# Per-tile completion semaphores for the first activation load, with the later batch loads recounted

A Trainium2 kernel in raw Bass, reviewed for correctness before it was run.

## The reference

~~~python
import numpy as np
import jax
import jax.numpy as jnp
def _softmax(x, axis=-1):
    return jax.nn.softmax(x, axis=axis)
def _gelu(x):
    return jax.nn.gelu(x, approximate=True)
def _silu(x):
    return jax.nn.silu(x)
def _sigmoid(x):
    return jax.nn.sigmoid(x)
def _layernorm(x, axis=-1, eps=1e-05):
    m = jnp.mean(x, axis=axis, keepdims=True)
    v = jnp.var(x, axis=axis, keepdims=True)
    return (x - m) / jnp.sqrt(v + eps)
def _scatter_add(tgt, idx, src, axis=0):
    return tgt.at[idx].add(src)
def _segment_sum(src, seg, n):
    return jax.ops.segment_sum(src, seg, n)
kernel_name = 'mk_sandwich_d1_jaxref_r4_ffcc90'
def setup_inputs(seed: int=0):
    np.random.seed(seed)
    _w = jnp.asarray
    def _L0_attn_setup():
        import jax, jax.numpy as jnp
        import numpy as np
        DIM = 512
        N_HEADS = 32
        N_KV_HEADS = 8
        HEAD_DIM = 64
        REPEATS = N_HEADS // N_KV_HEADS
        SLIDING_WINDOW = 256
        EPS = 1e-06
        B, T = (2, 512)
        def _alibi_slopes(n):
            r = 2.0 ** (-8.0 / n)
            return jnp.asarray([r ** i for i in range(n)], dtype=jnp.float32)
        def _rms_norm(x, w, eps):
            var = jnp.mean(x * x, axis=-1, keepdims=True)
            return x * jax.lax.rsqrt(var + eps) * w
        key = jax.random.key(seed)
        ks = jax.random.split(key, 6)
        s = 0.02
        return {'x': jax.random.normal(ks[0], (B, T, DIM), jnp.float32), 'wq': jax.random.normal(ks[1], (N_HEADS * HEAD_DIM, DIM), jnp.float32) * s, 'wk': jax.random.normal(ks[2], (N_KV_HEADS * HEAD_DIM, DIM), jnp.float32) * s, 'wv': jax.random.normal(ks[3], (N_KV_HEADS * HEAD_DIM, DIM), jnp.float32) * s, 'wo': jax.random.normal(ks[4], (DIM, N_HEADS * HEAD_DIM), jnp.float32) * s, 'q_norm_w': jnp.ones((N_HEADS * HEAD_DIM,), jnp.float32), 'k_norm_w': jnp.ones((N_KV_HEADS * HEAD_DIM,), jnp.float32)}
    _L0_attn_in = _L0_attn_setup()
    def _L0_ffn_setup():
        import jax, jax.numpy as jnp
        import numpy as np
        HIDDEN = 512
        INTER = 1408
        B, S = (2, 512)
        def _ternary(key, shape):
            return jax.random.randint(key, shape, -1, 2).astype(jnp.float32)
        key = jax.random.key(seed)
        ks = jax.random.split(key, 7)
        x = jax.random.normal(ks[0], (B, S, HIDDEN), dtype=jnp.float32)
        gate_w = _ternary(ks[1], (INTER, HIDDEN))
        up_w = _ternary(ks[2], (INTER, HIDDEN))
        down_w = _ternary(ks[3], (HIDDEN, INTER))
        gate_s = jax.random.uniform(ks[4], (INTER,), minval=0.01, maxval=0.1, dtype=jnp.float32)
        up_s = jax.random.uniform(ks[5], (INTER,), minval=0.01, maxval=0.1, dtype=jnp.float32)
        down_s = jax.random.uniform(ks[6], (HIDDEN,), minval=0.01, maxval=0.1, dtype=jnp.float32)
        return {'x': x, 'gate_w': gate_w, 'up_w': up_w, 'down_w': down_w, 'gate_s': gate_s, 'up_s': up_s, 'down_s': down_s}
    _L0_ffn_in = _L0_ffn_setup()
    _d = {'L0_attn_x': _L0_attn_in['x'], 'L0_attn_wq': _L0_attn_in['wq'], 'L0_attn_wk': _L0_attn_in['wk'], 'L0_attn_wv': _L0_attn_in['wv'], 'L0_attn_wo': _L0_attn_in['wo'], 'L0_attn_q_norm_w': _L0_attn_in['q_norm_w'], 'L0_attn_k_norm_w': _L0_attn_in['k_norm_w'], 'L0_ffn_gate_w': _L0_ffn_in['gate_w'], 'L0_ffn_up_w': _L0_ffn_in['up_w'], 'L0_ffn_down_w': _L0_ffn_in['down_w'], 'L0_ffn_gate_s': _L0_ffn_in['gate_s'], 'L0_ffn_up_s': _L0_ffn_in['up_s'], 'L0_ffn_down_s': _L0_ffn_in['down_s']}
    _x0 = _d['L0_attn_x']
    _d['L0_attn_x'] = jax.random.normal(jax.random.fold_in(jax.random.key(seed), 1), (4, 512, 512), dtype=_x0.dtype)
    del _x0
    return _d
def reference(L0_attn_x, L0_attn_wq, L0_attn_wk, L0_attn_wv, L0_attn_wo, L0_attn_q_norm_w, L0_attn_k_norm_w, L0_ffn_gate_w, L0_ffn_up_w, L0_ffn_down_w, L0_ffn_gate_s, L0_ffn_up_s, L0_ffn_down_s):
    def _L0_attn_ref(x, wq, wk, wv, wo, q_norm_w, k_norm_w):
        import jax, jax.numpy as jnp
        import numpy as np
        DIM = 512
        N_HEADS = 32
        N_KV_HEADS = 8
        HEAD_DIM = 64
        REPEATS = N_HEADS // N_KV_HEADS
        SLIDING_WINDOW = 256
        EPS = 1e-06
        B, T = (2, 512)
        def _alibi_slopes(n):
            r = 2.0 ** (-8.0 / n)
            return jnp.asarray([r ** i for i in range(n)], dtype=jnp.float32)
        def _rms_norm(x, w, eps):
            var = jnp.mean(x * x, axis=-1, keepdims=True)
            return x * jax.lax.rsqrt(var + eps) * w
        bsz, seqlen, _ = x.shape
        xq = _rms_norm(x @ wq.T, q_norm_w, EPS)
        xk = _rms_norm(x @ wk.T, k_norm_w, EPS)
        xv = x @ wv.T
        xq = xq.reshape(bsz, seqlen, N_HEADS, HEAD_DIM).transpose(0, 2, 1, 3)
        xk = xk.reshape(bsz, seqlen, N_KV_HEADS, HEAD_DIM).transpose(0, 2, 1, 3)
        xv = xv.reshape(bsz, seqlen, N_KV_HEADS, HEAD_DIM).transpose(0, 2, 1, 3)
        xk = jnp.repeat(xk, REPEATS, axis=1)
        xv = jnp.repeat(xv, REPEATS, axis=1)
        pos = jnp.arange(seqlen)
        dist = pos[None, :] - pos[:, None]
        slopes = _alibi_slopes(N_HEADS)
        alibi = slopes[:, None, None] * dist.astype(jnp.float32)
        allowed = (dist <= 0) & (dist >= -SLIDING_WINDOW)
        bias = jnp.where(allowed[None], alibi, -jnp.inf)
        scale = 1.0 / jnp.sqrt(jnp.asarray(HEAD_DIM, jnp.float32))
        scores = jnp.einsum('bhtd,bhsd->bhts', xq, xk) * scale + bias[None]
        attn = jax.nn.softmax(scores, axis=-1)
        out = jnp.einsum('bhts,bhsd->bhtd', attn, xv)
        out = out.transpose(0, 2, 1, 3).reshape(bsz, seqlen, N_HEADS * HEAD_DIM)
        return out @ wo.T
    def _L0_ffn_ref(x, gate_w, up_w, down_w, gate_s, up_s, down_s):
        import jax, jax.numpy as jnp
        import numpy as np
        HIDDEN = 512
        INTER = 1408
        B, S = (2, 512)
        def _ternary(key, shape):
            return jax.random.randint(key, shape, -1, 2).astype(jnp.float32)
        b, s, h = x.shape
        xf = x.reshape(b * s, h)
        g = jnp.einsum('th,ih->ti', xf, gate_w) * gate_s
        u = jnp.einsum('th,ih->ti', xf, up_w) * up_s
        hdn = jax.nn.silu(g) * u
        out = jnp.einsum('ti,hi->th', hdn, down_w) * down_s
        return out.reshape(b, s, -1)
    x = L0_attn_x
    x = x + _layernorm(_L0_attn_ref(_layernorm(x, axis=-1), L0_attn_wq, L0_attn_wk, L0_attn_wv, L0_attn_wo, L0_attn_q_norm_w, L0_attn_k_norm_w), axis=-1)
    x = x + _layernorm(_L0_ffn_ref(_layernorm(x, axis=-1), L0_ffn_gate_w, L0_ffn_up_w, L0_ffn_down_w, L0_ffn_gate_s, L0_ffn_up_s, L0_ffn_down_s), axis=-1)
    return x
_drawn_inputs = setup_inputs
def setup_inputs(seed=0):
    import zlib
    import numpy as np
    out = dict(_drawn_inputs(seed))
    spreads = {'L0_attn_q_norm_w': (1.0, 0.2), 'L0_attn_k_norm_w': (1.0, 0.2)}
    factors = {}
    for name, (base, spread) in spreads.items():
        noise = np.random.default_rng([zlib.crc32(name.encode()), seed]).standard_normal(out[name].shape)
        drawn = base * np.exp(spread * noise) if base else spread * noise
        out[name] = jnp.asarray(drawn.astype(out[name].dtype))
    for name, factor in factors.items():
        out[name] = (out[name] * factor).astype(out[name].dtype)
    return out
~~~

## The kernel before

This version failed with a semaphore race:

~~~text
SemaphoreRace: DVE (I-5112) waits for semaphore $101 x_loaded >= 16, which can be met by SP (I-52) (incremented it to 16) and also by SP (I-55) (incremented it to 64): on hardware the wait may pass after either.
~~~

Parts that the change does not touch are left out, as marked.

~~~python
from contextlib import ExitStack
import concourse.bass as bass
import numpy as np
from concourse import mybir
F32 = mybir.dt.float32
F32R = mybir.dt.float32r
F16 = mybir.dt.float16
ACT = mybir.ActivationFunctionType
ALU = mybir.AluOpType
P = 128
B, T, D = 4, 512, 512
H, G, HD = 32, 8, 64
REP = H // G
WINDOW = 256
INTER = 1408
KC = D // P
TT = T // P
QC, KVC = H * HD // P, G * HD // P
WQKV = (H + 2 * G) * HD
NB = WINDOW // P + 1
WIN = NB * P
IC = INTER // P
RMS_EPS, LN_EPS = 1e-6, 1e-5
BIG = 1e30
VSCALE = 1024.0
NGEMM = QC + KVC + TT
NSQ = QC + KVC - 2
TAIL_BANKS = (6, 4)
QK_RING = 4
LATE = 6
WBLOCKS = WQKV // T
WEIGHTS_DUE = (1, 5, 9, 13, QC + 2)
UNITS = 2 * TT * REP
LAG = TT + 1
STEP = 6
START = 2
LAGS = {"split": 3, "scores": 0, "transpose": 2, "exps": 0, "invert_sums": 1, "weigh": 4, "take": 5}
OF_FOUR_HEADS = ("invert_sums", "take")
DRAIN = max(LAGS.values())
RING = 4
PIECE = 3
DMA = 16
RATIO = 2.0 ** (-8.0 / H)
TINY = 1e-30
CONSTANTS = 6
# ... lines 46 to 59 left out
SCHEDULE = projection_schedule()
PIECES = feed_forward_pieces()
# ... lines 62 to 88 left out
def sandwich_layer(nc, x, wqT, wkT, wvT, woT, q_norm, k_norm, gateT, upT, downT, gate_s, up_s, down_s, out):
    x_t = x.rearrange("b (i p) d -> b p i d", p=P)
    out_t = out.rearrange("b (i p) d -> b p i d", p=P)
    x_flat = x.rearrange("b (i p) d -> (b i) p d", p=P)
    q_scr = nc.dram_tensor("q_scr", [B * H, HD, 2, T], F32, kind="Internal").ap()
    k_scr = nc.dram_tensor("k_scr", [B * G, HD, 2, T], F32, kind="Internal").ap()
    v_scr = nc.dram_tensor("v_scr", [B * G, P, TT, 2 * HD], F16, kind="Internal").ap()
    o_scr = nc.dram_tensor("o_scr", [B * TT, TT, P, 2 * REP * HD], F32, kind="Internal").ap()
    vn_scr = nc.dram_tensor("vn_scr", [P, G * HD], F32, kind="Internal").ap()
    z_scr = nc.dram_tensor("z_scr", [B * TT, P, D], F32, kind="Internal").ap()
    with ExitStack() as ctx:
        def sb(scope, name, shape, dt=F32):
            return scope.enter_context(nc.sbuf_tensor(name, shape, dt))
        def sem(name):
            return ctx.enter_context(nc.semaphore(name))
        def sems(names):
            return [sem(name) for name in names.split()]
        bank = [ctx.enter_context(nc.psum_tensor(f"bank{i}", [P, 512], F32)) for i in range(8)]
        ident = sb(ctx, "ident", [P, P])
        ones = sb(ctx, "ones", [P, P])
        stats = sb(ctx, "stats", [P, TT, 6])
        moments = sb(ctx, "moments", [P, TT, 2])
        var_eps = sb(ctx, "var_eps", [P, TT])
        rstd = sb(ctx, "rstd", [P, TT])
        minus_half = sb(ctx, "minus_half", [P, TT])
        eps_rms = sb(ctx, "eps_rms", [P, 1])
        eps_tiny = sb(ctx, "eps_tiny", [P, 1])
        warm = sb(ctx, "warm", [P, 1])
        dist = sb(ctx, "dist", [P, WIN])
        slopes = sb(ctx, "slopes", [P, H + 4 * REP])
        with ExitStack() as s1:
            w_hi = sb(s1, "w_hi", [P, WBLOCKS, KC, T], F32R)
            w_lo = sb(s1, "w_lo", [P, WBLOCKS, KC, T], F32R)
            xT_hi = sb(s1, "xT_hi", [P, KC, T], F32R)
            xT_lo = sb(s1, "xT_lo", [P, KC, T], F32R)
            x_in = sb(s1, "x_in", [P, TT, D])
            raw = sb(s1, "raw", [P, QC + KVC, T])
            square = sb(s1, "square", [P, 2, T])
            sum_sq = sb(s1, "sum_sq", [P, 2, T])
            inv_rms = sb(s1, "inv_rms", [P, 2, T])
            v_out = sb(s1, "v_out", [P, G, TT, 2, HD], F16)
            qn_raw = sb(s1, "qn_raw", [P, QC])
            norm_w = sb(s1, "norm_w", [P, QC + KVC])
            with ExitStack() as before_norms:
                w_stage = sb(before_norms, "w_stage", [P, 2, KC, T])
            qk = sb(s1, "qk", [P, QK_RING, 2, T], F32R)
        with ExitStack() as s2:
            q_st = sb(s2, "q_st", [P, 2, REP, T], F32R)
            k_st = sb(s2, "k_st", [P, 2, 2, T], F32R)
            v_st = sb(s2, "v_st", [P, 2, TT, 2 * HD], F16)
            bias = sb(s2, "bias", [P, 2, REP, WIN])
            v_norm = sb(s2, "v_norm", [P, G + 2, HD])
            u_sb = sb(s2, "u_sb", [P, RING, WIN])
            low = sb(s2, "low", [P, RING])
            p_sb = sb(s2, "p_sb", [P, RING, WIN])
            pT_hi = sb(s2, "pT_hi", [P, RING, WIN], F16)
            pT_lo = sb(s2, "pT_lo", [P, RING, WIN], F16)
            p_sum = sb(s2, "p_sum", [P, TT, REP])
            inv_sum = sb(s2, "inv_sum", [P, 2, REP])
            sb(s2, "spare", [P, REP * HD])
            o_raw = sb(s2, "o_raw", [P, 2, REP, HD])
            o_mid = sb(s2, "o_mid", [P, REP, HD])
            o_out = sb(s2, "o_out", [P, TT, REP, HD])
            wo_stage = sb(s2, "wo_stage", [P, TT, D])
            wo_hi = sb(s2, "wo_hi", [P, QC, D], F32R)
            wo_lo = sb(s2, "wo_lo", [P, QC, D], F32R)
            o_in = sb(s2, "o_in", [P, TT, 2 * REP * HD])
            oT_hi = sb(s2, "oT_hi", [P, 2, 4, P], F32R)
            oT_lo = sb(s2, "oT_lo", [P, 2, 4, P], F32R)
            x_res = sb(s2, "x_res", [P, D])
            y_n = sb(s2, "y_n", [P, D])
            z_out = sb(s2, "z_out", [P, D])
        with ExitStack() as s4:
            f_stage = sb(s4, "f_stage", [P, 2, KC * PIECE * P])
            gu = [sb(s4, "gu0", [P, 2, KC, 2, PIECE * P], F32R)]
            dn = [sb(s4, "dn0", [P, 2, PIECE, D], F32R)]
            gate_sc = sb(s4, "gate_sc", [P, IC])
            up_sc = sb(s4, "up_sc", [P, IC])
            down_sc = sb(s4, "down_sc", [P, D])
            zT_hi = sb(s4, "zT_hi", [P, KC, T], F32R)
            zT_lo = sb(s4, "zT_lo", [P, KC, T], F32R)
            z_in = sb(s4, "z_in", [P, TT, D])
            lo_counts = sb(s4, "lo_counts", [P, len(PIECES)])
            lo_count = sb(s4, "lo_count", [P, 1])
            lo_total = sb(s4, "lo_total", [1, 1])
            silu = sb(s4, "silu", [P, T])
            hid = sb(s4, "hid", [P, T])
            h_hi = sb(s4, "h_hi", [P, 2, T], F32R)
            h_lo = sb(s4, "h_lo", [P, 2, T], F32R)
            for at in range(PIECE, IC, PIECE):
                size = min(PIECE, IC - at)
                gu.append(sb(s4, f"gu{at // PIECE}", [P, 2, KC, 2, size * P], F32R))
                dn.append(sb(s4, f"dn{at // PIECE}", [P, 2, size, D], F32R))
            y_s = sb(s4, "y_s", [P, TT, D])
            z_res = sb(s4, "z_res", [P, TT, D])
        const_ready, x_loaded, norm_loaded, norm_ready, vn_stored = sems(
            "const_ready x_loaded norm_loaded norm_ready vn_stored")
        w_loaded = sems("w_loaded0 w_loaded1")
        w_hi_ready, w_ready, v_squared, v_norm_psum, v_norm_ready, v_inv_ready, v_scaled = sems(
            "w_hi_ready w_ready v_squared v_norm_psum v_norm_ready v_inv_ready v_scaled")
        ln_stats, ln_moments, ln_var, ln_rstd, ln_done = sems("ln_stats ln_moments ln_var ln_rstd ln_done")
        xT_psum, xT_hi_ready, xT_ready, gemm_done = sems("xT_psum xT_hi_ready xT_ready gemm_done")
        raw_ready, sq_ready, acc_ready, ssq_psum, root_ready, inv_ready = sems(
            "raw_ready sq_ready acc_ready ssq_psum root_ready inv_ready")
        scaled, qk_hi_ready, qk_ready, v_hi_ready, v_ready = sems("scaled qk_hi_ready qk_ready v_hi_ready v_ready")
        qk_stored, v_stored = sems("qk_stored0 qk_stored1 qk_stored2 qk_stored3"), sem("v_stored")
        held = sem("held")
        heads_loaded, v_loaded, o_stored, wo_loaded = sems("heads_loaded0 heads_loaded1"), sems("v_loaded0 v_loaded1"), sems("o_stored0 o_stored1 o_stored2 o_stored3"), sem("wo_loaded")
        dist_ready, bias_ready, vn_loaded = sems("dist_ready bias_ready vn_loaded")
        s_psum, u_ready, p_ready, pT_psum, pT_hi_ready, pT_ready, pv_done = sems(
            "s_psum u_ready p_ready pT_psum pT_hi_ready pT_ready pv_done")
        inv_sum_ready, o_raw_ready, o_mid_ready, o_ready = sems(
            "inv_sum_ready o_raw_ready o_mid_ready o_ready")
        wo_hi_ready, wo_ready, tile_loaded, res1_loaded, oT_psum, oT_hi_ready, oT_ready, oT_used = sems(
            "wo_hi_ready wo_ready tile_loaded res1_loaded oT_psum oT_hi_ready oT_ready oT_used")
        y_stats, y_moments, y_var, y_rstd, y_normed, z_ready, z_stored = sems(
            "y_stats y_moments y_var y_rstd y_normed z_ready z_stored")
        lo_ready, lo_counted, lo_summed = sems("lo_ready lo_counted lo_summed")
        f_loaded = sems("f_loaded0 f_loaded1")
        f_hi_ready, f_ready, scales_loaded, z_loaded, z_stats, z_moments, z_var, z_rstd, z_normed = sems(
            "f_hi_ready f_ready scales_loaded z_loaded z_stats z_moments z_var z_rstd z_normed")
        zT_psum, zT_hi_ready, zT_ready, gu_psum, silu_ready, hid_ready, h_hi_ready, h_ready = sems(
            "zT_psum zT_hi_ready zT_ready gu_psum silu_ready hid_ready h_hi_ready h_ready")
        down_done, ys_ready, f_stats, f_moments, f_var, f_rstd, f_normed, f_sum, res_loaded, out_stored = sems(
            "down_done ys_ready f_stats f_moments f_var f_rstd f_normed f_sum res_loaded out_stored")
        def piece(j):
            kind, at, size = PIECES[j]
            if kind == "down":
                src = f_stage[:, j % 2, 0:size * D].rearrange("p (c d) -> p c d", c=size)
                return (src, *(dn[at // PIECE][:, part] for part in range(2)))
            src = f_stage[:, j % 2, 0:KC * P * size].rearrange("p (k n) -> p k n", k=KC)
            g = ("gate", "up").index(kind)
            return (src, *(gu[at // PIECE][:, part, :, g] for part in range(2)))
        block = ctx.enter_context(nc.Block())
        def hold(eng):
            eng.sem_inc(held, 1)
        @block.sync
        def _(sp):
            w_src = [wqT[:, T * j:T * j + T] for j in range(H * HD // T)] + [wkT, wvT]
            def load_weights(j):
                at_least(sp, w_ready, j - 1)
                sp.dma_start(w_stage[:, j % 2], w_src[j].rearrange("(k p) n -> p k n", p=P)).then_inc(w_loaded[j % 2], DMA)
            for i in range(TT):
                sp.dma_start(x_in[:, i], x_t[0, :, i]).then_inc(x_loaded, DMA)
            load_weights(0)
            sp.dma_start(qn_raw[:], q_norm).then_inc(norm_loaded, DMA)
            sp.dma_start(norm_w[:, QC:], k_norm).then_inc(norm_loaded, DMA)
            for j in range(1, WBLOCKS):
                load_weights(j)
            def project(b, last=False):
                if not last:
                    sp.wait_ge(xT_psum, KC * b + KC)
                    sp.dma_start(x_in[:], x_t[bass.ds(b + 1, 1)].rearrange("a p i d -> p (a i) d")).then_inc(x_loaded, DMA)
                for kind, n in SCHEDULE:
                    if kind == "gemm" and n == QC + 1 and isinstance(b, int) and b == 0:
                        sp.wait_ge(v_norm_ready, 1)
                        sp.dma_start(vn_scr, raw[:, QC + KVC - 1]).then_inc(vn_stored, DMA)
                    if kind == "gemm" and n == NGEMM - 1:
                        sp.wait_ge(v_ready, TT * b + TT)
                        sp.dma_start(v_scr[bass.ds(b * G, G)].rearrange("g p i n -> p g (i n)"),
                                     v_out[:].rearrange("p g i t d -> p g (i t d)")).then_inc(v_stored, DMA)
                    if kind == "root" and n == 0 and last:
                        stage1_stored(b)
                        sp.wait_ge(vn_stored, DMA)
                        sp.wait_ge(gemm_done, NGEMM * b + QC)
                        load_heads(0, 0)
                        load_heads(0, 1)
                    if kind == "norm":
                        store_qk(b, n)
                    if kind == "late norm" and not (isinstance(b, int) and b == 0):
                        store_qk(b - 1, n)
            def store_qk(b, f):
                sp.wait_ge(qk_ready, (QC + KVC) * b + f + 1)
                scr, head = (q_scr, b * H + 2 * f) if f < QC else (k_scr, b * G + 2 * (f - QC))
                sp.dma_start(scr[bass.ds(head, 2)].rearrange("h d t n -> (h d) t n"),
                             qk[:, f % QK_RING].bitcast(F32)).then_inc(qk_stored[f % QK_RING], DMA)
            def stage1_stored(batches):
                for s in range(QK_RING):
                    sp.wait_ge(qk_stored[s], qk_stores(batches, 0))
                sp.wait_ge(v_stored, DMA * batches)
            def load_heads(n, s):
                at_least(sp, pv_done, UNITS * (n - 1) + UNITS // 2 * (s + 1))
                g = 2 * n + s
                for copy in range(2):
                    sp.dma_start(k_st[copy:P:2, s].bitcast(F32),
                                 k_scr[bass.ds(g, 1)].rearrange("a d t n -> (a d) t n")).then_inc(heads_loaded[s], DMA)
                sp.dma_start(q_st[:, s].bitcast(F32),
                             q_scr[bass.ds(g * REP, REP)].rearrange("h d t n -> (d t) h n")).then_inc(heads_loaded[s], DMA)
                sp.dma_start(v_st[:, s],
                             v_scr[bass.ds(g, 1)].rearrange("a p i n -> (a p) i n")).then_inc(v_loaded[s], DMA)
            project(0)
            with sp.Fori(1, B - 1) as b:
                project(b)
            project(B - 1, last=True)
            def store_o(n, s, tiles):
                for i in tiles:
                    sp.wait_ge(o_ready, 2 * TT * n + TT * s + i + 1)
                    sp.dma_start(o_scr[bass.ds(n, 1), i, :, s * REP * HD:(s + 1) * REP * HD].rearrange("a p c -> (a p) c"),
                                 o_out[:, i].rearrange("p r d -> p (r d)")).then_inc(o_stored[i], DMA)
            def load_o(b, i):
                at_least(sp, oT_psum, 4 * (TT * b + i))
                sp.dma_start(o_in[:], o_scr[bass.ds(b * TT, TT), bass.ds(i, 1)].rearrange("g a p c -> p (g a) c")).then_inc(tile_loaded, DMA)
            def load_residual(t):
                at_least(sp, z_ready, t)
                sp.dma_start(x_res[:], x_flat[bass.ds(t, 1)].rearrange("a p d -> (a p) d")).then_inc(res1_loaded, DMA)
            def store_z(t):
                sp.wait_ge(z_ready, t + 1)
                sp.dma_start(z_scr[bass.ds(t, 1)].rearrange("a p d -> (a p) d"), z_out[:]).then_inc(z_stored, DMA)
            def load_wo(group):
                at_least(sp, wo_ready, TT * group)
                hold(sp)
                sp.dma_start(wo_stage[:], woT.rearrange("(g c p) d -> g p c d", g=QC // TT, p=P)[bass.ds(group, 1)]
                             .rearrange("a p c d -> p (a c) d")).then_inc(wo_loaded, DMA)
            def attend(n, tile=None, wo=False):
                load_heads(n, 0)
                store_o(n - 1, 0, [TT - 1])
                if tile is not None:
                    for i in range(TT):
                        sp.wait_ge(o_stored[i], DMA * (2 * n - 1))
                    hold(sp)
                    load_o(*tile)
                store_o(n - 1, 1, range(TT - 1))
                load_heads(n, 1)
                store_o(n - 1, 1, [TT - 1])
                if wo:
                    load_wo(n - 1)
                store_o(n, 0, [0])
                if tile is not None:
                    t = TT * tile[0] + tile[1]
                    if not isinstance(t, int):
                        store_z(t - 1)
                    load_residual(t)
                store_o(n, 0, range(1, TT - 1))
            sp.wait_ge(gemm_done, NGEMM * B)
            sp.dma_start(v_norm[:, 0:G].rearrange("p g d -> p (g d)"), vn_scr).then_inc(vn_loaded, DMA)
            sp.dma_start(v_norm[:, G:G + 2].rearrange("p g d -> p (g d)"), vn_scr[:, 0:2 * HD]).then_inc(vn_loaded, DMA)
# ... lines 325 to 388 left out
        def _(pool):
# ... lines 390 to 397 left out
            def inverse_root(count, var_ready, value, done):
                pool.wait_ge(var_ready, value)
                nc.gpsimd.tensor_tensor(out=rstd[:, 0:count], in0=var_eps[:, 0:count], in1=minus_half[:, 0:count],
                                        op=ALU.pow).then_inc(done, 1)
            inverse_root(TT, ln_var, 1, ln_rstd)
            nc.gpsimd.iota(dist[:], pattern=[[-1, WIN]], base=WINDOW, channel_multiplier=1,
                           allow_small_or_imprecise_dtypes=True).then_inc(dist_ready, 1)
# ... lines 405 to 413 left out
            with pool.Fori(1, B) as b:
                inverse_root(TT, ln_var, b + 1, ln_rstd)
            def make_bias(n, q, s):
                at_least(pool, u_ready, UNITS * (n - 1) + UNITS // 2 * (s + 1))
# ... lines 418 to 505 left out
        def _(act):
# ... lines 507 to 518 left out
            def round_weights(j):
                act.wait_ge(w_loaded[j % 2], DMA * (j // 2 + 1))
                if j == WBLOCKS - 1:
                    act.wait_ge(v_scaled, 1)
                nc.scalar.activation(w_hi[:, j], w_stage[:, j % 2], ACT.Copy).then_inc(w_hi_ready, 1)
            def square_v():
                act.wait_ge(w_loaded[1], DMA * WBLOCKS // 2)
                for kc in range(KC):
                    nc.scalar.activation(raw[:, QC + kc], w_stage[:, 1, kc], ACT.Square).then_inc(v_squared, 1)
# ... lines 528 to 582 left out
                project(b)
            project(B - 1, last=True)
            nc.scalar.activation(warm[:], ones[:, 0:1], ACT.Exp)
            def exps(n, u):
                A, i, r = UNITS * n + u, u // REP % TT, u % REP
                a, w = 2 * TT * n + u // REP, P * window(i)[1]
                act.wait_ge(u_ready, A + 1)
                at_least(act, pT_psum, A - RING + 1)
                if r == 0:
                    at_least(act, inv_sum_ready, a - TT + 1)
                nc.scalar.activation(p_sb[:, u % RING, 0:w], u_sb[:, u % RING, 0:w], ACT.Exp, scale=-1.0,
                                     bias=low[:, u % RING:u % RING + 1],
                                     accum_out=p_sum[:, i, r:r + 1]).then_inc(p_ready, 1)
            def round_pT(n, u):
                A, w = UNITS * n + u, P * window(u // REP % TT)[1]
                act.wait_ge(pT_psum, A + 1)
                at_least(act, pv_done, A - RING + 1)
                nc.scalar.activation(pT_hi[:, u % RING, 0:w], bank[2 + u % 2][:, 0:w], ACT.Copy).then_inc(pT_hi_ready, 1)
            def round_oT(t, m, banks=(6,)):
                act.wait_ge(oT_psum, 4 * t + m + 1)
                at_least(act, oT_used, 4 * t + m - 1)
                nc.scalar.activation(oT_hi[:, m % 2].rearrange("p c n -> p (c n)"), bank[banks[m % len(banks)]][:], ACT.Copy).then_inc(oT_hi_ready, 1)
            def unit_work(n, u):
                for stage, nn, uu in due(n, u):
                    work = {"transpose": round_pT, "exps": exps}.get(stage)
                    if work:
                        work(nn, uu)
            def attend(n, tile=None):
                for u in range(UNITS):
                    unit_work(n, u)
                    if isinstance(n, int) and n == 0 and u + LATE < QC + KVC:
                        norm(B - 1, u + LATE)
                    m, at = divmod(u - START - 1, STEP)
                    if tile is not None and m in range(4) and at == 0:
                        round_oT(tile, m)
            attention_loops(act, attend)
            for u in range(UNITS, UNITS + DRAIN):
                unit_work(B * TT - 1, u)
            def finish_tile(t):
                for m in range(4):
                    round_oT(t, m, TAIL_BANKS)
            def round_zT(m):
                for kc in range(KC):
                    act.wait_ge(zT_psum, KC * m + kc + 1)
                    nc.scalar.activation(zT_hi[:, kc], bank[kc][:], ACT.Copy).then_inc(zT_hi_ready, 1)
            def round_piece(j):
                src, hi, _ = piece(j)
                act.wait_ge(f_loaded[j % 2], DMA * (j // 2 + 1))
                nc.scalar.activation(hi, src, ACT.Copy).then_inc(f_hi_ready, 1)
            for k in range(LAG):
                finish_tile(B * TT - LAG + k)
                if k == 0:
                    round_zT(0)
                if k in (1, 2):
                    round_piece(k - 1)
            round_piece(2)
            nc.scalar.activation(warm[:], ones[:, 0:1], ACT.Silu)
            act.wait_ge(scales_loaded, 3 * DMA)
            def feed_forward(m, last=False):
                for c in range(IC):
                    C = IC * m + c
                    act.wait_ge(gu_psum, 2 * C + 1)
                    at_least(act, hid_ready, C)
                    nc.scalar.activation(silu[:], bank[2 * (c % 2)][:], ACT.Silu, scale=gate_sc[:, c:c + 1]).then_inc(silu_ready, 1)
                    act.wait_ge(hid_ready, C + 1)
                    at_least(act, down_done, C - 1 + (c == 0))
                    nc.scalar.activation(h_hi[:, c % 2], hid[:], ACT.Copy).then_inc(h_hi_ready, 1)
                    if isinstance(m, int) and m == 0 and c + 3 < len(PIECES):
                        if c == 0:
                            act.wait_ge(z_stored, DMA * B * TT)
                        round_piece(c + 3)
                if not last:
                    round_zT(m + 1)
            feed_forward(0)
            with act.Fori(1, B - 1) as m:
                feed_forward(m)
            feed_forward(B - 1, last=True)
        @block.vector
        def _(dve):
            def layer_stats(k, loaded, value, tiles, stats_ready, moments_ready, var_ready):
                count = len(tiles)
                dve.wait_ge(loaded, value)
                for i, tile in enumerate(tiles):
                    nc.vector.bn_stats(stats[:, i], tile).then_inc(stats_ready, 1)
                for i in range(count):
                    dve.wait_ge(stats_ready, count * k + i + 1)
                    hold(dve)
                    nc.vector.bn_aggr(moments[:, i], stats[:, i]).then_inc(moments_ready, 1)
                dve.wait_ge(moments_ready, count * k + count)
                nc.vector.tensor_scalar_add(var_eps[:, 0:count], moments[:, 0:count, 1], LN_EPS).then_inc(var_ready, 1)
            def first_stats():
                for i in range(TT):
                    dve.wait_ge(x_loaded, DMA * (i + 1))
                    nc.vector.bn_stats(stats[:, i], x_in[:, i]).then_inc(ln_stats, 1)
                    if i:
                        dve.wait_ge(ln_stats, i)
                        nc.vector.bn_aggr(moments[:, i - 1], stats[:, i - 1]).then_inc(ln_moments, 1)
                dve.wait_ge(ln_stats, TT)
                nc.vector.bn_aggr(moments[:, TT - 1], stats[:, TT - 1]).then_inc(ln_moments, 1)
                dve.wait_ge(ln_moments, TT)
                nc.vector.tensor_scalar_add(var_eps[:], moments[:, :, 1], LN_EPS).then_inc(ln_var, 1)
            def layer_norm(k, dst, src, i, rstd_ready, normed):
                dve.wait_ge(rstd_ready, k + 1)
                nc.vector.tensor_scalar(dst, src, moments[:, i, 0:1], rstd[:, i:i + 1], ALU.subtract, ALU.mult).then_inc(normed, 1)
            def stats_x(b):
                layer_stats(b, x_loaded, DMA * (TT + b), [x_in[:, i] for i in range(TT)], ln_stats, ln_moments, ln_var)
            def norm_x(b):
                for i in range(TT):
                    layer_norm(b, x_in[:, i], x_in[:, i], i, ln_rstd, ln_done)
            def split_xT(b):
                for kc in range(KC):
                    dve.wait_ge(xT_hi_ready, KC * b + kc + 1)
                    nc.vector.tensor_tensor(xT_lo[:, kc], bank[4 + kc][:], xT_hi[:, kc].bitcast(F32), ALU.subtract).then_inc(xT_ready, 1)
            def split_weights(j):
                dve.wait_ge(w_hi_ready, j + 1)
                nc.vector.tensor_tensor(w_lo[:, j], w_stage[:, j % 2], w_hi[:, j].bitcast(F32), ALU.subtract).then_inc(w_ready, 1)
            def scale_v():
                dve.wait_ge(w_loaded[1], DMA * WBLOCKS // 2)
                dve.wait_ge(v_norm_ready, 1)
                nc.vector.reciprocal(inv_rms[:, 1], raw[:, QC + KVC - 1]).then_inc(v_inv_ready, 1)
                dve.wait_ge(v_inv_ready, 1)
                nc.vector.tensor_tensor(w_stage[:, 1], w_stage[:, 1], inv_rms[:, 1:2].broadcast_to([P, KC, T]), ALU.mult).then_inc(v_scaled, 1)
            def split_raw(b, f):
                dve.wait_ge(qk_hi_ready, (QC + KVC) * b + f + 1)
                nc.vector.tensor_tensor(qk[:, f % QK_RING, 1], raw[:, f], qk[:, f % QK_RING, 0].bitcast(F32), ALU.subtract).then_inc(qk_ready, 1)
            def norm(b, f):
                dve.wait_ge(inv_ready, 2 * b + f // QC + 1)
                nc.vector.scalar_tensor_tensor(raw[:, f], raw[:, f], norm_w[:, f:f + 1], inv_rms[:, f // QC],
                                               ALU.mult, ALU.mult).then_inc(scaled, 1)
                if f:
                    split_raw(b, f - 1)
                if f == QC + KVC - 1:
                    split_raw(b, f)
            def project(b, last=False):
                first = isinstance(b, int) and b == 0
                for kind, n in SCHEDULE:
                    if kind == "norm":
                        norm(b, n)
                    elif kind == "late norm":
                        if not first:
                            norm(b - 1, n)
                    elif kind == "root":
                        dve.wait_ge(root_ready, 2 * b + n + 1)
                        nc.vector.reciprocal(inv_rms[:, n], inv_rms[:, n]).then_inc(inv_ready, 1)
                    elif n < QC + KVC:
                        if first and n == QC + 1:
                            scale_v()
                        if first and n in WEIGHTS_DUE:
                            split_weights(WEIGHTS_DUE.index(n) + 1)
                        if not last and n == QC - 4:
                            stats_x(b + 1)
                        if n not in (0, QC):
                            m = n - 1 - n // QC
                            dve.wait_ge(sq_ready, (QC + KVC) * b + n + 1)
                            at_least(dve, acc_ready, NSQ * b + m)
                            nc.vector.tensor_tensor(sum_sq[:, n // QC], sum_sq[:, n // QC], square[:, m % 2], ALU.add).then_inc(acc_ready, 1)
                    else:
                        if n == QC + KVC and not last:
                            norm_x(b + 1)
                        if n == NGEMM - 1 and not last:
                            split_xT(b + 1)
                        dve.wait_ge(v_hi_ready, TT * b + n - QC - KVC + 1)
                        i = n - QC - KVC
                        nc.vector.tensor_tensor(v_out[:, :, i, 1], bank[n % 4][:].rearrange("p (g d) -> p g d", g=G), v_out[:, :, i, 0],
                                                ALU.subtract).then_inc(v_ready, 1)
            first_stats()
            norm_x(0)
            split_weights(0)
            dve.wait_ge(norm_loaded, 2 * DMA)
            nc.vector.tensor_scalar_mul(norm_w[:, 0:QC], qn_raw[:], -HD ** -0.5).then_inc(norm_ready, 1)
            split_xT(0)
            dve.wait_ge(norm_ready, 1)
            project(0)
            with dve.Fori(1, B - 1) as b:
                project(b)
            project(B - 1, last=True)
            def add_bias(n, u):
                A, i = UNITS * n + u, u // REP % TT
                _, tiles, at = window(i)
                w = P * tiles
                if u % (UNITS // 2) == 0:
                    dve.wait_ge(bias_ready, 2 * n + 2 * u // UNITS + 1)
                dve.wait_ge(s_psum, A + 1)
                at_least(dve, p_ready, A - RING + 1)
                hold(dve)
                nc.vector.tensor_tensor_reduce(out=u_sb[:, u % RING, 0:w], in0=bank[u % 2][:, 0:w],
                                               in1=bias[:, 2 * u // UNITS, u % REP, at:at + w], scale=1.0, scalar=BIG,
                                               op0=ALU.add, op1=ALU.min, accum_out=low[:, u % RING:u % RING + 1]).then_inc(u_ready, 1)
            def split_pT(n, u):
                w = P * window(u // REP % TT)[1]
                dve.wait_ge(pT_hi_ready, UNITS * n + u + 1)
                nc.vector.tensor_tensor(pT_lo[:, u % RING, 0:w], bank[2 + u % 2][:, 0:w], pT_hi[:, u % RING, 0:w],
                                        ALU.subtract).then_inc(pT_ready, 1)
            def invert_sums(n, u):
                a = 2 * TT * n + u // REP
                dve.wait_ge(p_ready, UNITS * n + u + 1)
                at_least(dve, o_mid_ready, a - 1)
                nc.vector.reciprocal(inv_sum[:, u // REP % 2], p_sum[:, u // REP % TT]).then_inc(inv_sum_ready, 1)
# ... lines 781 to 790 left out
            def stats_y(t, acc):
                layer_stats(t, oT_used, 4 * t + 4, [acc[:]], y_stats, y_moments, y_var)
            def norm_y(t, acc):
                at_least(dve, z_ready, t)
# ... lines 795 to 815 left out
            def stats_z(m):
                layer_stats(m, z_loaded, DMA * (m + 1), [z_in[:, i] for i in range(TT)], z_stats, z_moments, z_var)
            def norm_z(m):
                for i in range(TT):
# ... lines 820 to 852 left out
            def feed_forward(m, last=False):
                first = isinstance(m, int) and m == 0
                for c in range(IC):
                    C = IC * m + c
# ... lines 857 to 873 left out
                for i in range(TT):
                    nc.vector.tensor_tensor(y_s[:, i], bank[4 + i][:], down_sc[:], ALU.mult).then_inc(ys_ready, 1)
                layer_stats(m, ys_ready, TT * (m + 1), [y_s[:, i] for i in range(TT)], f_stats, f_moments, f_var)
                for i in range(TT):
                    layer_norm(m, y_s[:, i], y_s[:, i], i, f_rstd, f_normed)
# ... lines 879 to 884 left out
        def _(pe):
            pe.wait_ge(const_ready, CONSTANTS)
            def transpose_x(b):
                if isinstance(b, int) and b == 0:
                    for i in range(TT):
                        pe.wait_ge(ln_done, i + 1)
                        for kc in range(KC):
                            mm = nc.tensor.transpose(bank[4 + kc][:, P * i:P * i + P], x_in[:, i, P * kc:P * kc + P], ident[:])
                            if i == TT - 1:
                                mm.then_inc(xT_psum, 1)
# ... lines 895 to 897 left out
                for kc in range(KC):
                    for i in range(TT):
                        last = nc.tensor.transpose(bank[4 + kc][:, P * i:P * i + P], x_in[:, i, P * kc:P * kc + P], ident[:])
                    last.then_inc(xT_psum, 1)
            def sum_squares(b, n):
# ... lines 903 to 1046 left out
            def gate_and_up(m, c, exact):
                C = IC * m + c
# ... lines 1049 to 1094 left out
def kernel(L0_attn_x, L0_attn_wq, L0_attn_wk, L0_attn_wv, L0_attn_wo, L0_attn_q_norm_w, L0_attn_k_norm_w,
# ... lines 1096 to 1108 left out
    args = {name: nc.dram_tensor(name, a.shape, mybir.dt.from_np(a.dtype), kind="ExternalInput").ap() for name, a in arrays.items()}
    out = nc.dram_tensor("out", (B, T, D), F32, kind="ExternalOutput").ap()
# ... lines 1111 to 1114 left out
~~~

## The change

The first batch of x arrives as four separate tile DMAs, so that the layer-norm statistics of tile i can start before tile i+1 has landed. Each of these DMAs now signals its own semaphore, `tile_in[i]`, and `first_stats` waits on the one for the tile it reads. `x_loaded` is kept for the whole-batch loads of batches 1 to 3, so `stats_x(b)` now waits for `DMA * b`.

~~~diff
--- before.py
+++ after.py
@@ -182,9 +182,9 @@
             y_s = sb(s4, "y_s", [P, TT, D])
             z_res = sb(s4, "z_res", [P, TT, D])
         const_ready, x_loaded, norm_loaded, norm_ready, vn_stored = sems(
             "const_ready x_loaded norm_loaded norm_ready vn_stored")
-        w_loaded = sems("w_loaded0 w_loaded1")
+        w_loaded, tile_in = sems("w_loaded0 w_loaded1"), sems("tile_in0 tile_in1 tile_in2 tile_in3")
         w_hi_ready, w_ready, v_squared, v_norm_psum, v_norm_ready, v_inv_ready, v_scaled = sems(
             "w_hi_ready w_ready v_squared v_norm_psum v_norm_ready v_inv_ready v_scaled")
         ln_stats, ln_moments, ln_var, ln_rstd, ln_done = sems("ln_stats ln_moments ln_var ln_rstd ln_done")
         xT_psum, xT_hi_ready, xT_ready, gemm_done = sems("xT_psum xT_hi_ready xT_ready gemm_done")
@@ -228,9 +228,9 @@
             def load_weights(j):
                 at_least(sp, w_ready, j - 1)
                 sp.dma_start(w_stage[:, j % 2], w_src[j].rearrange("(k p) n -> p k n", p=P)).then_inc(w_loaded[j % 2], DMA)
             for i in range(TT):
-                sp.dma_start(x_in[:, i], x_t[0, :, i]).then_inc(x_loaded, DMA)
+                sp.dma_start(x_in[:, i], x_t[0, :, i]).then_inc(tile_in[i], DMA)
             load_weights(0)
             sp.dma_start(qn_raw[:], q_norm).then_inc(norm_loaded, DMA)
             sp.dma_start(norm_w[:, QC:], k_norm).then_inc(norm_loaded, DMA)
             for j in range(1, WBLOCKS):
@@ -671,9 +671,9 @@
                 dve.wait_ge(moments_ready, count * k + count)
                 nc.vector.tensor_scalar_add(var_eps[:, 0:count], moments[:, 0:count, 1], LN_EPS).then_inc(var_ready, 1)
             def first_stats():
                 for i in range(TT):
-                    dve.wait_ge(x_loaded, DMA * (i + 1))
+                    dve.wait_ge(tile_in[i], DMA)
                     nc.vector.bn_stats(stats[:, i], x_in[:, i]).then_inc(ln_stats, 1)
                     if i:
                         dve.wait_ge(ln_stats, i)
                         nc.vector.bn_aggr(moments[:, i - 1], stats[:, i - 1]).then_inc(ln_moments, 1)
@@ -684,9 +684,9 @@
             def layer_norm(k, dst, src, i, rstd_ready, normed):
                 dve.wait_ge(rstd_ready, k + 1)
                 nc.vector.tensor_scalar(dst, src, moments[:, i, 0:1], rstd[:, i:i + 1], ALU.subtract, ALU.mult).then_inc(normed, 1)
             def stats_x(b):
-                layer_stats(b, x_loaded, DMA * (TT + b), [x_in[:, i] for i in range(TT)], ln_stats, ln_moments, ln_var)
+                layer_stats(b, x_loaded, DMA * b, [x_in[:, i] for i in range(TT)], ln_stats, ln_moments, ln_var)
             def norm_x(b):
                 for i in range(TT):
                     layer_norm(b, x_in[:, i], x_in[:, i], i, ln_rstd, ln_done)
             def split_xT(b):
~~~

## The check

The check is the build for the chip, then a run in the instruction-level simulator with its race detector on. The run must end, and the outputs must be finite and agree with the reference within bounds. The ways it can end:

A. it passes
B. a data race: two accesses to the same memory (SBUF, PSUM or DRAM) that nothing orders, a PSUM bank conflict among them
C. a semaphore race: a wait that different increments can meet, or an increment or clear that is not ordered with a wait and can change what the wait sees
D. deadlock or hang: instructions wait on each other for ever, whether the build finds the cycle, the simulator stops, or the run times out
E. NaN or inf turns up in an output or on the way
F. wrong values: finite, but they differ from the reference by more than the check allows
G. a read of memory that was never written or still holds another tile's data, or an access out of bounds
H. the build refuses the kernel: no space, an operand or instruction that the hardware rules do not allow, or a check of the builder such as low-precision accumulation
I. the chip stops the program with an error

## The review, before the run

**The old fault.** Four unordered DMAs shared `x_loaded`, and DVE waited for 16, 32, 48 and 64. Any of the four could satisfy an intermediate value. Each DMA now has `.then_inc(tile_in[i], DMA)`. The only visible wait is `dve.wait_ge(tile_in[i], DMA)`, so each semaphore has one increment of 16 and one wait for 16. No other increment can meet it.

**`x_loaded` counts.** `project(b)` on SP loads batch b+1 when it is not the last, so there are three increments: 16, 32 and 48.
- DVE calls `stats_x(b + 1)` at `n == QC - 4`, which waits `DMA * (b + 1)`: 16 for b=0, then 32 and 48 inside `Fori(1, B - 1)`. The last trip neither loads nor waits. Counts match.
- The second increment is issued after `sp.wait_ge(xT_psum, KC * b + KC)`, that is 8 at b=1. Those transposes need `ln_done` for batch 1, which follows `norm_x(1)`, which follows DVE's wait for 16. Every increment is therefore ordered after the previous wait.

**Reuse of `x_in`.** The reload of all of `x_in` waits `xT_psum >= 4`. In the batch-0 path the increment sits on `i == TT - 1` for each kc, so four increments mean all sixteen transposes are done. Each tile passed `ln_done >= i + 1`, so the four tile DMAs and the in-place DVE writes precede the reload.

**`first_stats` against later trips.** It leaves `ln_stats` at 4, `ln_moments` at 4 and `ln_var` at 1. `layer_stats(1, ...)` waits 5 to 8 on `ln_stats` and 8 on `ln_moments`. Pool waits `ln_var` 1, then b+1. The intermediate `ln_stats` waits are met by in-order DVE increments. `var_eps` is rewritten only after `norm_x(0)` has seen `ln_rstd`, so Pool has finished reading it.

**Progress.** SP issues `load_weights(1..5)` before the batch-1 load. Load 5 needs `w_ready >= 4`, reached by `split_weights(3)` at n=9. DVE first waits on `x_loaded` at n=12, so there is no cycle.

**Other DMA semaphores with several increments.**
- `norm_loaded` is awaited only at its total.
- `w_loaded[j % 2]` has at most one unconsumed load, because load j waits `w_ready >= j - 1`.
- `o_stored[i]` is awaited at 2n-1 stores before the next store of that tile is issued.
- `qk_stored` is split by slot.
- The three loads on `heads_loaded[s]` are gated by `pv_done`. Their consumer wait is among the omitted lines.

**PSUM at the start.** PE writes banks 4 to 7 tile by tile. ACT reads bank 4+kc only after that bank's last transpose, and DVE reads it after `xT_hi_ready`. The engines are then in different banks. Packing four transposes into one bank accumulates nothing, so the clearing of written bits is harmless.

**Semaphore supply.** The old report gives `x_loaded` as $101, the second one allocated. The lists total about 110, so the explicit ones end near $213 after four more. That is inside the 256 the Trainium skill's overview page gives.

**Numerics, shapes and layout.** The change touches no arithmetic and no allocation in SBUF or PSUM.

**Least trust.** The earlier report concerns the first DVE wait of the kernel, so it says little about later phases. The aliasing of `qk` on `w_stage`, the reuse of stage-1 memory by stage 2, and the rewrite of `raw[:, QC + KVC - 1]` after the `vn_scr` store all rest partly on omitted lines. A leftover use of `x_loaded` there with the old offset of `TT` would hang, but Pool and PE follow `ln_var` and `ln_done` in the visible code.

A 80%, B 5%, C 6%, D 2%, E 1%, F 3%, G 1%, H 1%, I 1%

Forecast: A

## The result

The version passed the check.

## Why

The earlier run decides the main point. It failed on one wait: DVE's `x_loaded >= 16`, which SP's increment to 16 and its increment to 64 could both meet. Four tile DMAs of 16 each add up to 64, so both increments come from the first loop on SP. The diff changes only the semaphores of that loop and the two waits that depended on its counts, and the version now passes.

**First load.** Tile i is loaded with `.then_inc(tile_in[i], DMA)`, and DVE reads it after `dve.wait_ge(tile_in[i], DMA)`. Each semaphore gets one increment and has one visible wait, both 16. A completion of tile 3 can no longer stand in for tile 0. Keeping one semaphore with steps of 16 is the slip that the earlier run shows failing. Waiting once for 64 would fit the rule that only the total counts, but it would delay the first statistics (not run).

**Recounted later loads.** `x_loaded` now starts from 0 at the batch-1 load. The last `project` does not load, so three loads raise it to 16, 32 and 48. `stats_x(b)` waits `DMA * b`: 16, 32 and 48. Had the old `DMA * (TT + b)` stayed, batch 1 would wait for 80 while only one load of 16 had been issued. The next load needs transposes of that same batch, so DVE would wait for ever (not run).

**One load in flight on `x_loaded`.** SP issues the next load after `sp.wait_ge(xT_psum, KC * b + KC)`. For b=1 this is 8, which includes batch 1's four increments. Those transposes read the normalised batch, which DVE produces after its own wait for 16; the wait that orders them behind it is not printed for batch 1. A weaker wait here could put two loads in flight on one semaphore and bring back the first fault (not run).

**Overwriting `x_in`.** The batch-1 load covers all four tiles. It waits for `xT_psum >= 4`. For batch 0 each of those increments sits on the transpose with `i == TT - 1`, after `pe.wait_ge(ln_done, i + 1)` has been met for every tile. DVE waited on all four `tile_in` semaphores before it normalised, so the first loads and DVE's in-place writes also come first. No other engine needs to wait on `tile_in`.

**Statistics counts.** `first_stats` leaves `ln_stats` and `ln_moments` at 4 and `ln_var` at 1. `layer_stats(1, ...)` starts at 5 on `ln_stats` and ends at 8 on `ln_moments`, and Pool waits `b + 1` on `ln_var`. The change leaves these bases alone.

**Progress at the start.** SP reaches the batch-1 load after weight load 5, which needs `w_ready >= 4`. `split_weights(0)` and the entries 1, 5 and 9 of `WEIGHTS_DUE` supply it. DVE first asks for `x_loaded` at `n == QC - 4`, which is 12.

**Semaphore supply.** The lists hold 110 names, and 114 with the four new ones. With `x_loaded` at $101, numbers in the order of the lists end at $213. The build accepted this.

The pass does not show which lines protect the places only partly printed: the `ln_done` wait for batches after the first, the reuse of `raw[:, QC + KVC - 1]` after the `vn_scr` store, and the consumer of `heads_loaded`. It shows only that the whole held in this run.

## On a chip

The pass leaves timing open, and nothing shown compares a chip run of this kernel with the reference. For the changed waits the code leaves little open, since each now asks for the full count of a semaphore with one DMA in flight.

## The review in hindsight

The forecast was right. The deciding step was to count both halves of the change: one increment and one wait per `tile_in[i]`, and then `x_loaded` at 16, 32 and 48 against `DMA * (b + 1)` over every trip. It also checked that "Every increment is therefore ordered after the previous wait", which is what keeps `x_loaded`, which three loads still share, clear of the old fault.

The review went on to the other DMA semaphores with several increments, the right place to look for a second instance of the reported fault.

Two small flaws are real. "Those transposes need `ln_done` for batch 1" is stated as if read from the code, but the only printed wait on `ln_done` is in the batch-0 branch of `transpose_x`. For later batches the wait lies in lines left out, so the step should have been marked as an inference. The pass fits it. The line on `o_stored[i]` also says more than the print: the wait for 2n-1 stores sits under `if tile is not None` and comes before every other store of a tile, and what orders the remaining stores is not printed.

## What to carry to other kernels

When several DMAs may be in flight together and the consumer takes their data one at a time, give each its own semaphore; the Trainium skill's page "DMA: Bandwidth & Descriptors" asks for one per in-flight slot. Where DMAs share a semaphore, check that each wait asks for the total of all the DMAs that may have been issued by then, or that each next DMA is ordered after the wait for the previous count. After moving increments off a semaphore, recount every later wait on it from its new starting value, including waits inside loops.
